# A change to a kernel

A Trainium2 kernel in Tile for eight cores. Each change is traced through the code before it is run; then its result is given, and at the end why.

## The reference

~~~python
import numpy as np
import jax
import jax.numpy as jnp
def _softmax(x, axis=-1):
    return jax.nn.softmax(x, axis=axis)
def _gelu(x):
    return jax.nn.gelu(x, approximate=True)
def _silu(x):
    return jax.nn.silu(x)
def _sigmoid(x):
    return jax.nn.sigmoid(x)
def _layernorm(x, axis=-1, eps=1e-05):
    m = jnp.mean(x, axis=axis, keepdims=True)
    v = jnp.var(x, axis=axis, keepdims=True)
    return (x - m) / jnp.sqrt(v + eps)
def _scatter_add(tgt, idx, src, axis=0):
    return tgt.at[idx].add(src)
def _segment_sum(src, seg, n):
    return jax.ops.segment_sum(src, seg, n)
kernel_name = 'mk_seq_postln_d1_jaxref_r8_d2a7df'
def setup_float32(seed: int=0):
    np.random.seed(seed)
    _w = jnp.asarray
    def _L0_attn_setup():
        import jax, jax.numpy as jnp
        import numpy as np
        B, N, DIM = (2, 256, 128)
        H = 16
        HD = DIM // H
        key = jax.random.key(0)
        ks = jax.random.split(key, 4)
        x = jax.random.normal(ks[0], (B, N, DIM), dtype=jnp.float32)
        w_qkv = jax.random.normal(ks[1], (DIM, 3 * DIM), dtype=jnp.float32) / np.sqrt(DIM)
        w_proj = jax.random.normal(ks[2], (DIM, DIM), dtype=jnp.float32) / np.sqrt(DIM)
        b_proj = jax.random.normal(ks[3], (DIM,), dtype=jnp.float32) * 0.01
        return {'x': x, 'w_qkv': w_qkv, 'w_proj': w_proj, 'b_proj': b_proj}
    _L0_attn_in = _L0_attn_setup()
    def _L0_ffn_setup():
        import jax, jax.numpy as jnp
        import numpy as np
        D_MODEL = 128
        H_SHARED = 256
        H_ROUTED = 128
        N_EXPERTS = 8
        TOP_K = 2
        key = jax.random.key(0)
        ks = jax.random.split(key, 8)
        B, T = (2, 256)
        sc_d = 1.0 / np.sqrt(D_MODEL)
        sc_hs = 1.0 / np.sqrt(H_SHARED)
        sc_hr = 1.0 / np.sqrt(H_ROUTED)
        return {'x': jax.random.normal(ks[0], (B, T, D_MODEL), dtype=jnp.float32), 'router_w': jax.random.normal(ks[1], (N_EXPERTS, D_MODEL), dtype=jnp.float32) * sc_d, 'router_bias': jnp.zeros((N_EXPERTS,), dtype=jnp.float32), 'sw1': jax.random.normal(ks[2], (D_MODEL, H_SHARED), dtype=jnp.float32) * sc_d, 'sw3': jax.random.normal(ks[3], (D_MODEL, H_SHARED), dtype=jnp.float32) * sc_d, 'sw2': jax.random.normal(ks[4], (H_SHARED, D_MODEL), dtype=jnp.float32) * sc_hs, 'ew1': jax.random.normal(ks[5], (N_EXPERTS, D_MODEL, H_ROUTED), dtype=jnp.float32) * sc_d, 'ew2': jax.random.normal(ks[6], (N_EXPERTS, H_ROUTED, D_MODEL), dtype=jnp.float32) * sc_hr}
    _L0_ffn_in = _L0_ffn_setup()
    _d = {'L0_attn_x': _L0_attn_in['x'], 'L0_attn_w_qkv': _L0_attn_in['w_qkv'], 'L0_attn_w_proj': _L0_attn_in['w_proj'], 'L0_attn_b_proj': _L0_attn_in['b_proj'], 'L0_ffn_router_w': _L0_ffn_in['router_w'], 'L0_ffn_router_bias': _L0_ffn_in['router_bias'], 'L0_ffn_sw1': _L0_ffn_in['sw1'], 'L0_ffn_sw3': _L0_ffn_in['sw3'], 'L0_ffn_sw2': _L0_ffn_in['sw2'], 'L0_ffn_ew1': _L0_ffn_in['ew1'], 'L0_ffn_ew2': _L0_ffn_in['ew2']}
    _x0 = _d['L0_attn_x']
    _d['L0_attn_x'] = jax.random.normal(jax.random.fold_in(jax.random.key(0), 1), (8, 1024, 128), dtype=_x0.dtype)
    del _x0
    return _d
def reference_float32(L0_attn_x, L0_attn_w_qkv, L0_attn_w_proj, L0_attn_b_proj, L0_ffn_router_w, L0_ffn_router_bias, L0_ffn_sw1, L0_ffn_sw3, L0_ffn_sw2, L0_ffn_ew1, L0_ffn_ew2):
    def _L0_attn_ref(x, w_qkv, w_proj, b_proj):
        import jax, jax.numpy as jnp
        import numpy as np
        B, N, DIM = (2, 256, 128)
        H = 16
        HD = DIM // H
        b, n, c = x.shape
        scale = HD ** (-0.5)
        qkv = jnp.einsum('bnc,cd->bnd', x, w_qkv)
        qkv = qkv.reshape(b, n, 3, H, HD).transpose(2, 0, 3, 1, 4)
        q, k, v = (qkv[0], qkv[1], qkv[2])
        q = q * scale
        attn = jnp.einsum('bhnd,bhmd->bhnm', q, k)
        attn = jax.nn.softmax(attn, axis=-1)
        out = jnp.einsum('bhnm,bhmd->bhnd', attn, v)
        out = out.transpose(0, 2, 1, 3).reshape(b, n, c)
        return jnp.einsum('bnc,cd->bnd', out, w_proj) + b_proj
    def _L0_ffn_ref(x, router_w, router_bias, sw1, sw3, sw2, ew1, ew2):
        import jax, jax.numpy as jnp
        import numpy as np
        D_MODEL = 128
        H_SHARED = 256
        H_ROUTED = 128
        N_EXPERTS = 8
        TOP_K = 2
        B, T, C = x.shape
        xf = x.reshape(-1, C)
        shared_out = jax.nn.silu(xf @ sw1) * (xf @ sw3) @ sw2
        s = jax.nn.sigmoid((xf @ router_w.T).astype(jnp.float32))
        sel_scores = s + router_bias.astype(jnp.float32)
        _, topk_idx = jax.lax.top_k(sel_scores, TOP_K)
        s_sel = jnp.take_along_axis(s, topk_idx, axis=1)
        denom = s_sel.sum(axis=1, keepdims=True)
        gates = jnp.where(denom > 1e-09, s_sel / (denom + 1e-09), 1.0 / TOP_K).astype(x.dtype)
        one_hot = jax.nn.one_hot(topk_idx, N_EXPERTS, dtype=x.dtype)
        comb = jnp.einsum('nke,nk->ne', one_hot, gates)
        h = jax.nn.gelu(jnp.einsum('nd,edh->neh', xf, ew1), approximate=False)
        y = jnp.einsum('neh,ehd->ned', h, ew2)
        routed_out = jnp.einsum('ned,ne->nd', y, comb)
        return (shared_out + routed_out).reshape(B, T, C)
    x = L0_attn_x
    x = _layernorm(x + _L0_attn_ref(x, L0_attn_w_qkv, L0_attn_w_proj, L0_attn_b_proj), axis=-1)
    x = _layernorm(x + _L0_ffn_ref(x, L0_ffn_router_w, L0_ffn_router_bias, L0_ffn_sw1, L0_ffn_sw3, L0_ffn_sw2, L0_ffn_ew1, L0_ffn_ew2), axis=-1)
    return x
_drawn_inputs = setup_float32
def setup_float32(seed=0):
    import zlib
    import numpy as np
    out = dict(_drawn_inputs(seed))
    spreads = {'L0_ffn_router_bias': (0.0, 0.1)}
    factors = {}
    for name, (base, spread) in spreads.items():
        noise = np.random.default_rng([zlib.crc32(name.encode()), seed]).standard_normal(out[name].shape)
        drawn = base * np.exp(spread * noise) if base else spread * noise
        out[name] = jnp.asarray(drawn.astype(out[name].dtype))
    for name, factor in factors.items():
        out[name] = (out[name] * factor).astype(out[name].dtype)
    return out
def setup_inputs():
    return {k: jnp.asarray(v).astype(jnp.bfloat16) for k, v in setup_float32(0).items()}
def reference(**inputs):
    out = reference_float32(**{k: v.astype(jnp.float32) for k, v in inputs.items()})
    return jax.tree.map(lambda v: v.astype(jnp.bfloat16), out)
~~~

## The kernel

This version passes the check below. Lines that stand in the diff are not repeated here, as marked.

~~~python
import concourse.tile as tile
from concourse import bass, mybir
from concourse.masks import make_identity
from concourse.kernels.custom_comms.mesh import tile_mesh_allgather_device
BF = mybir.dt.bfloat16
F32 = mybir.dt.float32
I32 = mybir.dt.int32
I16 = mybir.dt.int16
ACTF = mybir.ActivationFunctionType
OP = mybir.AluOpType
ET = mybir.EngineType
# ... lines 12 to 18 stand in the diff
QS = (HD ** -0.5) * LOG2E * 128.0
# ... lines 20 to 25 stand in the diff
def kernel(tc, ins, outs):
    nc = tc.nc
    out = outs[0]
# ... lines 29 to 43 stand in the diff
        nc.scalar.dma_start(out=W[:], in_=ins["L0_attn_w_qkv"][:, :])
        nc.sync.dma_start(out=X[:, 4:8, :], in_=xr[:, 4:8, :])
        rw8 = cp.tile([8, 128], BF, name="rw8")
# ... lines 47 to 65 stand in the diff
        identf = cp.tile([128, 128], F32, name="identf")
        make_identity(nc, identf[:])
# ... lines 68 to 76 stand in the diff
        nc.gpsimd.memset(VB[:], PB)
        xT = cp.tile([128, 8, 128], BF, name="xT")
        xTf = xT[:].rearrange("c t p -> c (t p)")
        QT = cp.tile([128, 4, NT], BF, name="QT")
        Qd = cp.tile([128, NT], BF, name="Qd")
        KT = cp.tile([128, NT], BF, name="KT")
        hsel = cp.tile([128, 4], F32, name="hsel")
        nc.vector.tensor_reduce(
            out=hsel[:], in_=identf[:].rearrange("p (g j d) -> p j g d", g=4, j=4), axis=mybir.AxisListType.XY, op=OP.add)
        qsel = cp.tile([128, 1], F32, name="qsel")
        nc.vector.tensor_scalar(out=qsel[:], in0=hsel[:, 0:1], scalar1=QS, scalar2=None, op0=OP.mult)
        def xpose(hf, pool, tag):
            xps = pool.tile([128, 4, 128], BF, name="xps", tag=tag)
            for t in range(4):
                nc.tensor.transpose(xps[:, t, :], X[:, hf * 4 + t, :], ident[:])
            return xps
        def proj_qk(p, qk, half):
            nc.tensor.matmul(p, lhsT=W[:, qk * 128:qk * 128 + 128], rhs=xTf[:, half * 512:half * 512 + 512], start=True, stop=True)
        def misc_k1():
            p = psd.tile([128, 512], F32, name="k1", tag="d")
            proj_qk(p[:], 1, 1)
            nc.vector.tensor_copy(out=KT[:, 512:1024], in_=p[:])
        def mask_q(half, j0):
            c = slice(half * 512, half * 512 + 512)
            for j in range(j0, 4):
                nc.gpsimd.tensor_scalar(out=QT[:, j, c], in0=Qd[:, c], scalar1=hsel[:, j:j + 1], scalar2=1.0, op0=OP.mult, op1=OP.mult)
        def misc_q1():
            p = psd.tile([128, 512], F32, name="q1", tag="d")
# ... lines 105 to 114 stand in the diff
            nc.gpsimd.tensor_scalar(out=VB[:, k, :, 0:8], in0=Va[:, k, :, 0:8], scalar1=PB, scalar2=1.0, op0=OP.mult, op1=OP.mult)
        def misc_rw():
            rwp = psd.tile([128, 8], BF, name="rwp", tag="d")
            nc.tensor.transpose(rwp[:], rw8[:], ident[0:8, 0:8])
# ... lines 119 to 125 stand in the diff
            for t in range(n):
                nc.vector.bn_stats(out=st[:, t, :], in_=y[:, t, :])
            for t in range(n):
                nc.vector.bn_aggr(out=mv[:, t, :], in_=st[:, t, :])
# ... lines 130 to 140 stand in the diff
        def newbank(shape, dt, name):
# ... lines 142 to 193 stand in the diff
            nc.vector.tensor_tensor(out=sel[:], in0=s[:], in1=rbf[:].unsqueeze(1).to_broadcast([128, T, E]), op=OP.add)
# ... lines 195 to 274 stand in the diff
                nc.vector.tensor_copy(out=cts[:], in_=ctp[:])
                cbd = dr.tile([T * E, 128], BF, name="cbd" + sx)
# ... lines 277 to 305 stand in the diff
            b, j, kg, g = slot
            t0, T = BLOCKS[b]
            r, w = 4 // T, T * 128
            R = slice(32 * g, 32 * g + 32)
            for kk in range(r):
                kt = kg * r + kk
                nc.tensor.matmul(
                    dst[:, kk * w:kk * w + w], lhsT=KT[R, kt * 128:kt * 128 + 128],
                    rhs=QT[R, j, t0 * 128:t0 * 128 + w], start=True, stop=True)
        def dve_exp(td):
            ib = dp.tile([128, 512], I16, name="ib")
            nc.vector.tensor_scalar(out=ib[:], in0=td[:], scalar1=16256.0, scalar2=0.0, op0=OP.add, op1=OP.max)
            mb = dp.tile([128, 512], I16, name="mb")
            nc.vector.tensor_scalar(out=mb[:], in0=ib[:], scalar1=0x7F, scalar2=0x3F80, op0=OP.bitwise_and, op1=OP.bitwise_or)
            eb = dp.tile([128, 512], I16, name="eb")
            nc.vector.tensor_scalar(out=eb[:], in0=ib[:], scalar1=0x7F80, scalar2=None, op0=OP.bitwise_and)
            em = dp.tile([128, 512], BF, name="em")
            nc.vector.tensor_tensor(out=em[:], in0=ib[:].bitcast(BF), in1=mb[:].bitcast(BF), op=OP.mult)
            return [(VA, em), (VB, eb[:].bitcast(BF))]
        avt = {}
        cnt = {}
        need = {}
        def avs(items):
            for (b, j, kg, g), rhs_list in items:
                t0, T = BLOCKS[b]
                r, w = 4 // T, T * 128
                if (b, j) not in avt:
                    avt[(b, j)] = pav.tile([128, 512], F32, name="avt", tag="av")
                A = avt[(b, j)]
                for n, (V, P) in enumerate(rhs_list):
                    for kk in range(r):
                        c = cnt.get((b, j, g), 0)
                        cnt[(b, j, g)] = c + 1
                        first, final = c == 0, c == need[(b, j, g)] - 1
                        cw = w if first or final else 256
                        for c0 in range(0, w, cw):
                            nc.tensor.matmul(
                                A[32 * g:32 * g + 32, c0:c0 + cw], lhsT=V[:, kg * r + kk, 4 * g + j, :],
                                rhs=P[:, kk * w + c0:kk * w + c0 + cw],
                                start=first, stop=final, tile_position=(0, 32 * g))
        def finish_group(b, j):
            t0, T = BLOCKS[b]
            w = T * 128
            A = avt.pop((b, j))
            As = wp.tile([128, 512], BF, name="As")
            nc.vector.tensor_copy(out=As[:, 0:w], in_=A[:, 0:w])
            return As
        def finish_group2(b, j, As):
            t0, T = BLOCKS[b]
            tp = pav.tile([128, T, 4, 32], BF, name="tp", tag="av")
            for t in range(T):
                nc.tensor.transpose(tp[:, t, :, :].rearrange("p g d -> p (g d)"), As[:, t * 128:t * 128 + 128], ident[:])
            rec = wp.tile([128, T, 4, 1], F32, name="rec" + str(T))
            nc.vector.reciprocal(out=rec[:], in_=tp[:, :, :, 8:9])
            nc.vector.tensor_tensor(
                out=O[:, t0:t0 + T, :, :].rearrange("p t (g j) d -> p t j g d", j=4)[:, :, j], in0=tp[:, :, :, 0:8],
                in1=rec[:].to_broadcast([128, T, 4, 8]), op=OP.mult)
# ... lines 363 to 379 stand in the diff
                t = psa.tile([128, 3, 512], F32, name="sc", tag="s")
                for u, slot in enumerate(slots):
                    score(t[:, u, :], slot)
# ... lines 383 to 468 stand in the diff
                    same = [it for it in avq if it[1][0:2] == key]
                    avq = [it for it in avq if it[1][0:2] != key]
                    avs([(it[1], it[2]) for it in same])
# ... lines 472 to 492 stand in the diff
~~~

## The check

Each version is built for the chip and then run in the instruction-level simulator with its race detector on. The run must end, and the outputs must be finite and agree with the reference within bounds. A version can fail by a data race, a semaphore race, a deadlock, NaN or inf, wrong values, a read of memory that it has not written, or a refusal by the build. The simulator fills memory that was never written with NaN and refuses most reads of bytes that still belong to an earlier tile. Tile gives a tile its slot at its first write; tiles of one tag take their slots in the order in which the code first writes them, while other ready work may be reordered; a deadlock over slots is found when the kernel is built.

## Change 1, to the kernel above

~~~diff
--- before.py
+++ after.py
@@ -12,7 +12,7 @@
 NT = 1024
 H = 16
 HD = 8
-D = 128
+D_ = 128
 E = 8
 LOG2E = 1.4426950408889634
 LN2 = 0.6931471805599453
@@ -20,6 +20,8 @@
 ESC = LN2 / 128.0
 PA = 0.33203125
 PB = 0.66796875
+STEP = 1.335
+INF = 1.0e9
 BLOCKS = [(0, 4), (4, 2), (6, 2)]
 def input_shard_spec():
     return {"L0_attn_x": (("core_a", "core_b", "hbm"), None, None)}
@@ -29,15 +31,15 @@
     x = ins["L0_attn_x"]
     with (
         tc.sbuf_pool(name="const", bufs=1) as cp,
-        tc.sbuf_pool(name="pp", bufs=7) as pp,
-        tc.sbuf_pool(name="dp", bufs=4) as dp,
+        tc.sbuf_pool(name="pp", bufs=8) as pp,
+        tc.sbuf_pool(name="dp", bufs=6) as dp,
         tc.sbuf_pool(name="work", bufs=2) as wp,
         tc.psum_pool(name="psd", bufs=1) as psd,
         tc.psum_pool(name="pav", bufs=1) as pav,
         tc.tile_pool(name="dr", bufs=2, space=bass.MemoryType.DRAM) as dr,
-        tc.manual_schedule(engines={ET.PE, ET.Activation}),
+        tc.manual_schedule(engines={ET.PE, ET.Activation, ET.DVE}),
     ):
-        X = cp.tile([128, 8, D], BF, name="X")
+        X = cp.tile([128, 8, D_], BF, name="X")
         xr = x[0].rearrange("(p t) c -> p t c", t=8)
         W = cp.tile([128, 384], BF, name="W")
         nc.sync.dma_start(out=X[:, 0:4, :], in_=xr[:, 0:4, :])
@@ -47,19 +49,19 @@
         nc.sync.dma_start(out=rw8[:], in_=ins["L0_ffn_router_w"][:, :])
         rbias = cp.tile([128, 8], BF, name="rbias")
         nc.sync.dma_start(out=rbias[:], in_=ins["L0_ffn_router_bias"][:].unsqueeze(0).to_broadcast([128, 8]))
-        bproj = cp.tile([1, D], BF, name="bproj")
+        bproj = cp.tile([1, D_], BF, name="bproj")
         nc.sync.dma_start(out=bproj[:], in_=ins["L0_attn_b_proj"][:].unsqueeze(0))
-        Wp = cp.tile([128, D], BF, name="Wp")
+        Wp = cp.tile([128, D_], BF, name="Wp")
         nc.sync.dma_start(out=Wp[:], in_=ins["L0_attn_w_proj"][:, :])
         sw1 = cp.tile([128, 256], BF, name="sw1")
         nc.sync.dma_start(out=sw1[:], in_=ins["L0_ffn_sw1"][:, :])
         sw3 = cp.tile([128, 256], BF, name="sw3")
         nc.sync.dma_start(out=sw3[:], in_=ins["L0_ffn_sw3"][:, :])
-        sw2 = cp.tile([128, 2, D], BF, name="sw2")
+        sw2 = cp.tile([128, 2, D_], BF, name="sw2")
         nc.sync.dma_start(out=sw2[:], in_=ins["L0_ffn_sw2"].rearrange("(k p) d -> p k d", p=128))
         ew1 = cp.tile([128, E, 128], BF, name="ew1")
         nc.sync.dma_start(out=ew1[:], in_=ins["L0_ffn_ew1"].rearrange("e d h -> d e h"))
-        ew2 = cp.tile([128, E, D], BF, name="ew2")
+        ew2 = cp.tile([128, E, D_], BF, name="ew2")
         nc.sync.dma_start(out=ew2[:], in_=ins["L0_ffn_ew2"].rearrange("e h d -> h e d"))
         ident = cp.tile([128, 128], BF, name="ident")
         make_identity(nc, ident[:])
@@ -68,9 +70,9 @@
         ones1 = cp.tile([1, 128], BF, name="ones1")
         nc.vector.memset(ones1[:], 1.0)
         mhalf = cp.tile([128, 4], F32, name="mhalf")
-        nc.gpsimd.memset(mhalf[:], -0.5)
+        nc.vector.memset(mhalf[:], -0.5)
         Va = cp.tile([128, 8, H, 32], BF, name="Va")
-        nc.gpsimd.memset(Va[:], 1.0)
+        nc.vector.memset(Va[:], 1.0)
         VA = cp.tile([128, 8, H, 32], BF, name="VA")
         VB = cp.tile([128, 8, H, 32], BF, name="VB")
         nc.gpsimd.memset(VA[:], PA)
@@ -105,10 +107,12 @@
             proj_qk(p[:], 0, 1)
             nc.vector.tensor_scalar(out=Qd[:, 512:1024], in0=p[:], scalar1=QS, scalar2=None, op0=OP.mult)
             mask_q(1, 0)
-        def misc_v(hf):
+        def misc_v1():
             vps = psd.tile([128, 4, 128], F32, name="vps", tag="d")
             for t in range(4):
-                nc.tensor.matmul(vps[:, t, :], lhsT=xT[:, hf * 4 + t, :], rhs=W[:, 256:384], start=True, stop=True)
+                nc.tensor.matmul(vps[:, t, :], lhsT=xT[:, 4 + t, :], rhs=W[:, 256:384], start=True, stop=True)
+            evac_v(1, vps)
+        def evac_v(hf, vps):
             k = slice(hf * 4, hf * 4 + 4)
             nc.vector.tensor_copy(out=Va[:, k, :, 0:8], in_=vps[:].rearrange("p t (h d) -> p t h d", h=H))
             nc.gpsimd.tensor_scalar(out=VA[:, k, :, 0:8], in0=Va[:, k, :, 0:8], scalar1=PA, scalar2=1.0, op0=OP.mult, op1=OP.mult)
@@ -119,7 +123,7 @@
             nc.vector.tensor_copy(out=rwT[:], in_=rwp[:])
             nc.vector.tensor_copy(out=rbf[:], in_=rbias[:])
         O = cp.tile([128, 8, H, HD], BF, name="O")
-        def layernorm(dst, y, n):
+        def ln_stats(y, n):
             st = wp.tile([128, n, 6], F32, name="ln_st")
             mv = wp.tile([128, n, 2], F32, name="ln_mv")
             rs = wp.tile([128, n], F32, name="ln_rs")
@@ -130,11 +134,21 @@
             ve = wp.tile([128, n], F32, name="ln_ve")
             nc.gpsimd.tensor_scalar(out=ve[:], in0=mv[:, :, 1], scalar1=1.0, scalar2=1e-5, op0=OP.mult, op1=OP.add)
             nc.gpsimd.tensor_tensor(out=rs[:], in0=ve[:], in1=mhalf[:, 0:n], op=OP.pow)
+            return mv, rs
+        def ln_apply(dst, y, n, mr):
+            mv, rs = mr
             for t in range(n):
                 nc.vector.tensor_scalar(
                     out=dst[:, t, :], in0=y[:, t, :], scalar1=mv[:, t, 0:1], scalar2=rs[:, t:t + 1],
                     op0=OP.subtract, op1=OP.mult,
                 )
+        clock = [0]
+        dve_t = [0.0]
+        def D(c, after=0.0):
+            dve_t[0] = max(dve_t[0], after, clock[0] * STEP + 0.3) + c
+            return dve_t[0]
+        def PEnow():
+            return (clock[0] + 1) * STEP + 0.6
         banks = [(psd, "d")]
         rot = [0]
         gp = []
@@ -142,52 +156,66 @@
             rot[0] += 1
             pool, tag = banks[rot[0] % len(banks)]
             return pool.tile(shape, dt, name=name, tag=tag)
-        def ffn(t0, T, mode):
+        inject = []
+        def ffn(t0, T, tail):
             N = T * 128
-            ds = lambda i: bass.ts(i, 128)
-            sx = str(T)
-            sb = f"_{t0}"
-            def bank(shape, dt, name):
-                return newbank(shape, dt, name)
+            ts = lambda i: bass.ts(i, 128)
+            sx, sb = str(T), f"_{t0}"
+            bank = newbank
             atp = bank([128, T, 128], BF, "atp")
             for t in range(T):
                 nc.tensor.transpose(atp[:, t, :], O[:, t0 + t, :, :].rearrange("p h d -> p (h d)"), ident[:])
             aT = wp.tile([128, T, 128], BF, name="aT" + sx)
             nc.vector.tensor_copy(out=aT[:], in_=atp[:])
-            yield 1, 2, 0.2 * T
-            yp = bank([128, T, D], F32, "yp")
+            e = D(0.06 + 0.07 * T, PEnow())
+            yield e, e + 0.2, True
+            yp = bank([128, T, D_], F32, "yp")
             for t in range(T):
                 nc.tensor.matmul(yp[:, t, :], lhsT=ident[:], rhs=X[:, t0 + t, :], start=True, stop=False)
                 nc.tensor.matmul(yp[:, t, :], lhsT=ones1[:], rhs=bproj[:], start=False, stop=False)
                 nc.tensor.matmul(yp[:, t, :], lhsT=aT[:, t, :], rhs=Wp[:], start=False, stop=True)
-            y1 = wp.tile([128, T, D], F32, name="y1" + sx, bufs=1)
-            layernorm(y1, yp, T)
-            yield 4, 4, 0.5 * T + 0.3
+            y1 = wp.tile([128, T, D_], F32, name="y1" + sx, bufs=1)
+            mr = ln_stats(yp, T)
+            e = D(0.28 * T, PEnow() + 0.2 * T)
+            yield INF, e + 0.55 + 0.17 * T, False
+            ln_apply(y1, yp, T, mr)
+            e = D(0.32 * T)
+            yield e, e + 0.1, True
             ytp = bank([128, T, 128], F32, "ytp")
             for t in range(T):
                 nc.tensor.transpose(ytp[:, t, :], y1[:, t, :], identf[:])
             yT = wp.tile([128, N], BF, name="yT" + sb, bufs=1)
-            yTf = wp.tile([128, T, 128], F32, name="yTf" + sx, bufs=1)
             yL = wp.tile([128, T, 128], BF, name="yL" + sx, bufs=1)
-            if mode == "tail":
+            yT3 = yT[:].rearrange("d (t p) -> d t p", t=T)
+            if tail:
                 nc.scalar.copy(yT[:], ytp[:].rearrange("d t p -> d (t p)"))
-                nc.vector.tensor_tensor(out=yL[:], in0=ytp[:], in1=yT[:].rearrange("d (t p) -> d t p", t=T), op=OP.subtract)
-                yield 0, 0, 0
+                nc.vector.tensor_tensor(out=yL[:], in0=ytp[:], in1=yT3, op=OP.subtract)
+                yield
             else:
+                yTf = wp.tile([128, T, 128], F32, name="yTf" + sx, bufs=1)
                 nc.vector.tensor_copy(out=yTf[:], in_=ytp[:])
                 nc.gpsimd.tensor_copy(out=yT[:], in_=yTf[:].rearrange("d t p -> d (t p)"))
-                nc.gpsimd.tensor_tensor(out=yL[:], in0=yTf[:], in1=yT[:].rearrange("d (t p) -> d t p", t=T), op=OP.subtract)
-                yield 1, 4, 0.2 * T
+                nc.gpsimd.tensor_tensor(out=yL[:], in0=yTf[:], in1=yT3, op=OP.subtract)
+                e = D(0.06 + 0.14 * T, PEnow())
+                yield e, e + 0.3 + 0.55 * T, True
             rp = bank([128, T, E], F32, "rp")
             for t in range(T):
-                nc.tensor.matmul(rp[:, t, :], lhsT=yT[:, t * 128:t * 128 + 128], rhs=rwT[:], start=True, stop=False)
+                nc.tensor.matmul(rp[:, t, :], lhsT=yT[:, ts(t)], rhs=rwT[:], start=True, stop=False)
                 nc.tensor.matmul(rp[:, t, :], lhsT=yL[:, t, :], rhs=rwT[:], start=False, stop=True)
-            if mode == "tail":
-                yield 0, 0, 0
+            if tail:
+                aps = [bank([128, N], F32, "ap_") for _ in range(2)]
+                for k in range(2):
+                    nc.tensor.matmul(aps[k][:], lhsT=sw1[:, ts(k)], rhs=yT[:], start=True, stop=True)
             else:
-                yield 2, 1, 0
+                yield INF, PEnow() - 0.7, False
             th = wp.tile([128, T, E], F32, name="th" + sx)
             nc.scalar.activation(out=th[:], in_=rp[:], func=ACTF.Tanh, scale=0.5)
+            if tail:
+                tas = []
+                for k in range(2):
+                    ta = wp.tile([128, N], F32, name="tat" + sx)
+                    nc.scalar.activation(out=ta[:], in_=aps[k][:], func=ACTF.Tanh, scale=0.5)
+                    tas.append(ta)
             s = wp.tile([128, T, E], F32, name="s" + sx)
             nc.vector.tensor_scalar(out=s[:], in0=th[:], scalar1=0.5, scalar2=0.5, op0=OP.mult, op1=OP.add)
             sel = wp.tile([128, T, E], F32, name="sel" + sx)
@@ -195,80 +223,84 @@
             top = wp.tile([128, T, 8], F32, name="top" + sx)
             for t in range(T):
                 nc.vector.max(out=top[:, t, :], in_=sel[:, t, :])
+            SH = wp.tile([128, 2, N], BF, name="SH" + sb, bufs=1)
+            us = []
+            def sh1(k, ap_, ta):
+                u = wp.tile([128, N], F32, name="u" + sx)
+                nc.vector.scalar_tensor_tensor(out=u[:], in0=ta[:], scalar=1.0, in1=ap_[:], op0=OP.add, op1=OP.mult)
+                us.append(u)
+            def sh2(k):
+                bp = bank([128, N], F32, "bp")
+                nc.tensor.matmul(bp[:], lhsT=sw3[:, ts(k)], rhs=yT[:], start=True, stop=True)
+                nc.vector.scalar_tensor_tensor(out=SH[:, k, :], in0=us[k][:], scalar=0.5, in1=bp[:], op0=OP.mult, op1=OP.mult)
+            if tail:
+                sh1(0, aps[0], tas[0])
             nc.vector.memset(top[:, :, 2:8], -3.0e38)
             rep = wp.tile([128, T, E], F32, name="rep" + sx)
             for t in range(T):
                 nc.vector.match_replace(out=rep[:, t, :], in_to_replace=top[:, t, :], in_values=sel[:, t, :], imm_value=-3.3e38)
+            if tail:
+                sh1(1, aps[1], tas[1])
             mask = wp.tile([128, T, E], F32, name="mask" + sx)
             nc.vector.tensor_tensor(out=mask[:], in0=rep[:], in1=sel[:], op=OP.not_equal)
             gs = wp.tile([128, T, E], F32, name="gs" + sx)
             nc.vector.tensor_tensor(out=gs[:], in0=mask[:], in1=s[:], op=OP.mult)
             den = wp.tile([128, T], F32, name="den" + sx)
             nc.vector.tensor_reduce(out=den[:], in_=gs[:], axis=mybir.AxisListType.X, op=OP.add)
-            ok = wp.tile([128, T], F32, name="ok" + sx)
-            nc.vector.tensor_scalar(out=ok[:], in0=den[:], scalar1=1e-9, scalar2=None, op0=OP.is_gt)
+            if tail:
+                sh2(0)
             de = wp.tile([128, T], F32, name="de" + sx)
             nc.vector.tensor_scalar(out=de[:], in0=den[:], scalar1=1e-9, scalar2=None, op0=OP.add)
+            hh = wp.tile([128, T], F32, name="hh" + sx)
+            nc.vector.tensor_scalar(out=hh[:], in0=den[:], scalar1=1e-9, scalar2=0.5, op0=OP.is_le, op1=OP.mult)
             rc = wp.tile([128, T], F32, name="rc" + sx)
             nc.vector.reciprocal(out=rc[:], in_=de[:])
-            nc.vector.tensor_tensor(out=rc[:], in0=rc[:], in1=ok[:], op=OP.mult)
-            hh = wp.tile([128, T], F32, name="hh" + sx)
-            nc.vector.tensor_scalar(out=hh[:], in0=ok[:], scalar1=-0.5, scalar2=0.5, op0=OP.mult, op1=OP.add)
+            if tail:
+                sh2(1)
+            rg = wp.tile([128, T], F32, name="rg" + sx)
+            nc.vector.scalar_tensor_tensor(out=rg[:], in0=den[:], scalar=1e-9, in1=rc[:], op0=OP.is_gt, op1=OP.mult)
             c1 = wp.tile([128, T, E], F32, name="c1" + sx)
-            nc.vector.tensor_tensor(out=c1[:], in0=gs[:], in1=rc[:].unsqueeze(2).to_broadcast([128, T, E]), op=OP.mult)
-            c2 = wp.tile([128, T, E], F32, name="c2" + sx)
-            nc.vector.tensor_tensor(out=c2[:], in0=mask[:], in1=hh[:].unsqueeze(2).to_broadcast([128, T, E]), op=OP.mult)
+            for t in range(T):
+                nc.vector.tensor_scalar(out=c1[:, t, :], in0=s[:, t, :], scalar1=rg[:, t:t + 1], scalar2=hh[:, t:t + 1], op0=OP.mult, op1=OP.add)
             comb = wp.tile([128, T, E], BF, name="comb" + sb)
-            nc.vector.tensor_tensor(out=comb[:], in0=c1[:], in1=c2[:], op=OP.add)
-            yield 1, 2, 2.5
-            SH = wp.tile([128, 2, N], BF, name="SH" + sb, bufs=1)
-            def sh0(k):
-                ap_ = bank([128, N], F32, "ap_")
-                nc.tensor.matmul(ap_[:], lhsT=sw1[:, k * 128:k * 128 + 128], rhs=yT[:], start=True, stop=True)
-                return ap_
-            def sh1(ap_):
-                ta = wp.tile([128, N], F32, name="ta" + sx, bufs=1)
-                nc.scalar.activation(out=ta[:], in_=ap_[:], func=ACTF.Tanh, scale=0.5)
-                u = wp.tile([128, N], F32, name="u" + sx)
-                nc.vector.scalar_tensor_tensor(out=u[:], in0=ta[:], scalar=1.0, in1=ap_[:], op0=OP.add, op1=OP.mult)
-                return u
-            def sh2(k, u):
-                bp = bank([128, N], F32, "bp")
-                nc.tensor.matmul(bp[:], lhsT=sw3[:, k * 128:k * 128 + 128], rhs=yT[:], start=True, stop=True)
-                nc.vector.scalar_tensor_tensor(out=SH[:, k, :], in0=u[:], scalar=0.5, in1=bp[:], op0=OP.mult, op1=OP.mult)
+            nc.vector.tensor_tensor(out=comb[:], in0=c1[:], in1=mask[:], op=OP.mult)
             G = wp.tile([128, E, N], BF, name="G" + sb, bufs=1)
             GC = wp.tile([128, E, N], BF, name="GC" + sb, bufs=1)
-            per = 1024 // N
-            def gelu(e0):
-                hp = gp[0].tile([128, per, N], F32, name="hp" + sx, tag="s")
-                for i in range(per):
+            def gelu_mm(e0, n, pool):
+                hp = pool.tile([128, n, N], F32, name="hp" + sx, tag="s")
+                for i in range(n):
                     nc.tensor.matmul(hp[:, i, :], lhsT=ew1[:, e0 + i, :], rhs=yT[:], start=True, stop=True)
-                nc.scalar.activation(out=G[:, e0:e0 + per, :], in_=hp[:], func=ACTF.Gelu)
-            if mode == "tail":
+                return hp
+            def gelu_act(e0, n, hp):
+                nc.scalar.activation(out=G[:, e0:e0 + n, :], in_=hp[:], func=ACTF.Gelu)
+            if tail:
+                per = 1024 // N
                 for e0 in range(0, E, per):
-                    gelu(e0)
-                us = [sh1(sh0(k)) for k in range(2)]
-                for k in range(2):
-                    sh2(k, us[k])
-                yield 0, 0, 0
+                    gelu_act(e0, per, gelu_mm(e0, per, gp[0]))
+                yield
                 pe = 4 // T
-                for e in range(0, E, pe):
+                for e0 in range(0, E, pe):
                     cb = bank([128, pe, T, 128], F32, "cb")
                     for q in range(pe):
                         for t in range(T):
-                            nc.tensor.matmul(cb[:, q, t, :], lhsT=comb[:, t, e + q:e + q + 1].to_broadcast([128, 128]), rhs=ident[:], start=True, stop=True)
+                            nc.tensor.matmul(cb[:, q, t, :], lhsT=comb[:, t, e0 + q:e0 + q + 1].to_broadcast([128, 128]), rhs=ident[:], start=True, stop=True)
                     nc.vector.tensor_tensor(
-                        out=GC[:, e:e + pe, :], in0=G[:, e:e + pe, :], in1=cb[:].rearrange("m q t p -> m q (t p)"), op=OP.mult)
+                        out=GC[:, e0:e0 + pe, :], in0=G[:, e0:e0 + pe, :], in1=cb[:].rearrange("m q t p -> m q (t p)"), op=OP.mult)
             else:
-                us = []
+                e = D(2.6 + 0.25 * T, PEnow() - 0.4)
+                yield clock[0] * STEP + 1.0, PEnow(), True
                 for k in range(2):
-                    ap_ = sh0(k)
-                    yield 3, 1, 0
-                    us.append(sh1(ap_))
-                    yield 2, 2, 0.15 * T
-                for k in range(2):
-                    sh2(k, us[k])
-                    yield 1, 2, 0.15 * T
+                    ap_ = bank([128, N], F32, "ap_")
+                    nc.tensor.matmul(ap_[:], lhsT=sw1[:, ts(k)], rhs=yT[:], start=True, stop=True)
+                    yield INF, PEnow() - 0.7, False
+                    ta = wp.tile([128, N], F32, name="ta" + sx, bufs=1)
+                    nc.scalar.activation(out=ta[:], in_=ap_[:], func=ACTF.Tanh, scale=0.5)
+                    sh1(k, ap_, ta)
+                    e = D(0.06 + 0.14 * T, PEnow() - 0.3)
+                    yield e, e + 0.1, True
+                    sh2(k)
+                    e = D(0.06 + 0.14 * T, PEnow())
+                    yield e, e, True
                 ctp = bank([T * E, 128], BF, "ctp")
                 nc.tensor.transpose(ctp[:], comb[:].rearrange("p t e -> p (t e)"), ident[:])
                 cts = wp.tile([T * E, 128], BF, name="cts" + sx)
@@ -277,29 +309,45 @@
                 nc.sync.dma_start(out=cbd[:], in_=cts[:])
                 cbs = wp.tile([128, T, E, 128], BF, name="cbs" + sb, bufs=1)
                 nc.sync.dma_start(out=cbs[:].rearrange("q t e p -> q (t e) p"), in_=cbd[:].unsqueeze(0).to_broadcast([128, T * E, 128]))
-                yield "late"
-                for e0 in range(0, E, per):
-                    gelu(e0)
-                    for e in range(e0, e0 + per):
-                        eng = nc.gpsimd if e % 2 else nc.vector
-                        eng.tensor_tensor(out=GC[:, e, :].rearrange("h (t p) -> h t p", t=T), in0=G[:, e, :].rearrange("h (t p) -> h t p", t=T), in1=cbs[:, :, e, :], op=OP.mult)
-                    yield "gelu"
-            op_ = bank([128, T, D], F32, "op_")
-            for t in range(T):
-                nc.tensor.matmul(op_[:, t, :], lhsT=yT[:, ds(t)], rhs=ident[:], start=True, stop=False)
+                e = D(0.14, PEnow())
+                yield e, e, False
+                done = []
+                per = 1536 // N
+                groups = [(e0, min(per, E - e0)) for e0 in range(0, E, per)]
+                yield "gelu"
+                for e0, n in groups:
+                    inject.append((lambda e0=e0, n=n: gelu_mm(e0, n, psa_pool[0]), lambda hp, e0=e0, n=n: (gelu_act(e0, n, hp), done.append(clock[0] * STEP))))
+                while len(done) < len(groups):
+                    yield 0.0, 0.0, False
+                for e0 in range(E):
+                    eng = nc.gpsimd if e0 % 2 else nc.vector
+                    eng.tensor_tensor(out=GC[:, e0, :].rearrange("h (t p) -> h t p", t=T), in0=G[:, e0, :].rearrange("h (t p) -> h t p", t=T), in1=cbs[:, :, e0, :], op=OP.mult)
+                e = max(D(4 * (0.07 + 0.067 * T), done[-1] + 1.4), done[-1] + 1.6 + 1.1 * T)
+                yield 0.0, e, True
+            op_ = bank([128, T, D_], F32, "op_")
+            for t in range(T):
+                nc.tensor.matmul(op_[:, t, :], lhsT=yT[:, ts(t)], rhs=ident[:], start=True, stop=False)
                 for k in range(2):
-                    nc.tensor.matmul(op_[:, t, :], lhsT=SH[:, k, ds(t)], rhs=sw2[:, k, :], start=False, stop=False)
-                for e in range(E):
-                    nc.tensor.matmul(op_[:, t, :], lhsT=GC[:, e, ds(t)], rhs=ew2[:, e, :], start=False, stop=(e == E - 1))
-            zo = wp.tile([128, T, D], BF, name="zo" + sb)
-            layernorm(zo, op_, T)
-            ev = wp.tile([128, 8, T * D], BF, name="ev" + sb, bufs=1)
+                    nc.tensor.matmul(op_[:, t, :], lhsT=SH[:, k, ts(t)], rhs=sw2[:, k, :], start=False, stop=False)
+                for e0 in range(E):
+                    nc.tensor.matmul(op_[:, t, :], lhsT=GC[:, e0, ts(t)], rhs=ew2[:, e0, :], start=False, stop=(e0 == E - 1))
+                if not tail and t < T - 1:
+                    yield INF, 0.0, False
+            zo = wp.tile([128, T, D_], BF, name="zo" + sb)
+            mr = ln_stats(op_, T)
+            if not tail:
+                e = D(0.28 * T, PEnow() + 0.6)
+                yield INF, e + 0.55 + 0.17 * T, False
+            ln_apply(zo, op_, T, mr)
+            e = D(0.32 * T)
+            ev = wp.tile([128, 8, T * D_], BF, name="ev" + sb, bufs=1)
             tile_mesh_allgather_device(
                 tc, ev[:], zo[:].rearrange("p t c -> p (t c)"), "R p f -> S p R f", replica_groups=[list(range(8))])
             nc.sync.dma_start(
                 out=out.rearrange("r (p t) c -> p r t c", t=8)[:, :, t0:t0 + T, :],
                 in_=ev[:].rearrange("p r (t c) -> p r t c", t=T))
-            yield 0
+            if not tail:
+                yield e, INF, False
         stream = [(b, j, kg, g) for b in range(len(BLOCKS)) for j in range(4) for kg in range(2 * BLOCKS[b][1]) for g in range(4)]
         left = list(stream)
         def score(dst, slot):
@@ -363,17 +411,19 @@
         rwT = cp.tile([128, 8], BF, name="rwT")
         rbf = cp.tile([128, 8], F32, name="rbf")
         gens = []
+        psa_pool = []
         with tc.psum_pool(name="psa", bufs=2) as psa:
+            psa_pool.append(psa)
             inflight = []
-            pos = [0]
-            debt = [0.0]
-            psd_free = [0]
+            psd_free = [0.0]
             for slot in stream:
                 q = (slot[0], slot[1], slot[3])
                 need[q] = need.get(q, 0) + 4 // BLOCKS[slot[0]][1]
-            def extra(slot):
-                need[(slot[0], slot[1], slot[3])] += 4 // BLOCKS[slot[0]][1]
             def prefetch(use_dve):
+                if inject:
+                    mm, act = inject.pop(0)
+                    inflight.append((None, act, mm()))
+                    return
                 if not left:
                     return
                 slots = [left.pop(0) for _ in range(min(3, len(left)))]
@@ -383,86 +433,100 @@
                 dv = []
                 if use_dve and len(left) > 6:
                     slot = left.pop(0)
-                    extra(slot)
+                    need[(slot[0], slot[1], slot[3])] += 4 // BLOCKS[slot[0]][1]
                     td = psd.tile([128, 512], F32, name="sd", tag="d")
                     score(td[:], slot)
                     dv.append((slot, dve_exp(td)))
-                    debt[0] += 1.35
+                    e = D(0.6, PEnow() - 0.1)
+                    psd_free[0] = e
+                    dv.append(D(0.8))
                 inflight.append((slots, t, dv))
-            x0 = xpose(0, psd, "d")
-            nc.vector.tensor_copy(out=xT[:, 0:2, :], in_=x0[:, 0:2, :])
-            nc.scalar.copy(xT[:, 2:4, :], x0[:, 2:4, :])
-            lead = psa.tile([128, 3, 512], F32, name="lead", tag="s")
-            proj_qk(lead[:, 0, :], 0, 0)
-            proj_qk(lead[:, 1, :], 1, 0)
-            nc.vector.tensor_scalar(out=QT[:, 0, 0:512], in0=lead[:, 0, :], scalar1=qsel[:], scalar2=None, op0=OP.mult)
-            nc.scalar.copy(KT[:, 0:512], lead[:, 1, :])
-            nc.vector.tensor_scalar(out=Qd[:, 0:512], in0=lead[:, 0, :], scalar1=QS, scalar2=None, op0=OP.mult)
+            xa = psd.tile([128, 2, 128], BF, name="xa", tag="d")
+            xb = pav.tile([128, 2, 128], BF, name="xb", tag="av")
+            for t in range(2):
+                nc.tensor.transpose(xa[:, t, :], X[:, t, :], ident[:])
+            for t in range(2):
+                nc.tensor.transpose(xb[:, t, :], X[:, 2 + t, :], ident[:])
+            nc.vector.tensor_copy(out=xT[:, 0:2, :], in_=xa[:])
+            nc.scalar.copy(xT[:, 2:4, :], xb[:])
+            lq = psa.tile([128, 512], F32, name="lq", tag="s")
+            lk = psa.tile([128, 512], F32, name="lk", tag="s")
+            proj_qk(lq[:], 0, 0)
+            proj_qk(lk[:], 1, 0)
+            nc.vector.tensor_scalar(out=QT[:, 0, 0:512], in0=lq[:], scalar1=qsel[:], scalar2=None, op0=OP.mult)
+            nc.scalar.copy(KT[:, 0:512], lk[:])
+            x1 = xpose(1, pav, "av")
+            v0 = psd.tile([128, 4, 128], F32, name="v0", tag="d")
+            for t in range(4):
+                nc.tensor.matmul(v0[:, t, :], lhsT=xT[:, t, :], rhs=W[:, 256:384], start=True, stop=True)
+            nc.vector.tensor_scalar(out=Qd[:, 0:512], in0=lq[:], scalar1=QS, scalar2=None, op0=OP.mult)
+            prefetch(False)
+            evac_v(0, v0)
+            nc.vector.tensor_copy(out=xT[:, 4:8, :], in_=x1[:])
             mask_q(0, 1)
             prefetch(False)
-            x1 = xpose(1, pav, "av")
-            nc.vector.tensor_copy(out=xT[:, 4:8, :], in_=x1[:])
-            misc_v(0)
-            prefetch(False)
-            pend = [misc_k1, lambda: misc_v(1), misc_rw, misc_q1]
+            dve_t[0] = 0.8
+            pend = [misc_k1, misc_v1, misc_q1, misc_rw]
             avq = []
             fin = []
-            hold = 0
+            hold = 0.0
             i = -1
             while inflight:
                 i += 1
+                clock[0] = i
                 slots, sc, dv = inflight.pop(0)
-                n = len(slots)
-                P = pp.tile([128, 3, 512], BF, name="P")
-                nc.scalar.activation(out=P[:, 0:n, :], in_=sc[:, 0:n, :], func=ACTF.Exp, scale=ESC)
-                for u, slot in enumerate(slots):
-                    avq.append((i + 1, slot, [(Va, P[:, u, :])]))
-                for slot, rhs in dv:
-                    avq.append((i + 2, slot, rhs))
-                debt[0] = max(0.0, debt[0] - 1.33)
-                misc = None
-                if pend:
-                    misc = pend[0]
+                if slots is None:
+                    sc(dv)
                 else:
+                    n = len(slots)
+                    P = pp.tile([128, 3, 512], BF, name="P")
+                    nc.scalar.activation(out=P[:, 0:n, :], in_=sc[:, 0:n, :], func=ACTF.Exp, scale=ESC)
+                    for u, slot in enumerate(slots):
+                        avq.append((0.0, slot, [(Va, P[:, u, :])]))
+                    if dv:
+                        avq.append((dv[1], dv[0][0], dv[0][1]))
+                pe_t = (i + 1) * STEP
+                def run(bank_turn):
                     for gn in gens:
-                        if gn[0] != "late" and gn[0] <= i:
-                            misc = gn
-                            break
-                prefetch(misc is None and debt[0] < 1.0 and psd_free[0] <= i)
-                while fin and (fin[0][0] <= i or not inflight):
+                        if gn[1] <= (pe_t if bank_turn else i * STEP + 0.2) and gn[2] == bank_turn and (not bank_turn or psd_free[0] <= pe_t):
+                            r = next(gn[0])
+                            if r == "gelu":
+                                gn[1], gn[2] = (0.0, False) if gelu_ok(gn) else (INF, "gelu")
+                                continue
+                            if r[0] > 0.0:
+                                psd_free[0] = r[0]
+                            gn[1], gn[2] = r[1], r[2]
+                def gelu_ok(gn):
+                    if gn is gens[-1] and len(gens) == 2:
+                        gens[0][1], gens[0][2] = 0.0, False
+                        return True
+                    return False
+                run(False)
+                want = not any(gn[2] is True and gn[1] <= pe_t + STEP for gn in gens) and not pend
+                prefetch(want and dve_t[0] <= pe_t + 0.5 and psd_free[0] <= pe_t + 0.1)
+                while fin and (fin[0][0] <= pe_t or not inflight):
                     _, b, j, As = fin.pop(0)
                     finish_group2(b, j, As)
-                    hold = i + 2
-                    debt[0] += 0.4
+                    hold = D(0.35, PEnow() - 0.1)
                     if j == 3 and b < 2:
-                        gens.append([i + 3, ffn(BLOCKS[b][0], BLOCKS[b][1], "late")])
-                if i >= hold and not fin and avq:
+                        gens.append([ffn(BLOCKS[b][0], BLOCKS[b][1], False), hold + 0.1, True])
+                if pe_t >= hold and not fin and avq:
                     key = avq[0][1][0:2]
                     same = [it for it in avq if it[1][0:2] == key]
-                    closing = any(it[1][0:2] != key for it in avq) or not inflight
-                    ready = [it for it in same if it[0] <= i or not inflight]
+                    closing = any(it[1][0:2] != key for it in avq) or not left
+                    ready = [it for it in same if it[0] <= pe_t or not inflight]
                     if inflight:
-                        ready = ready[:8]
+                        ready = ready[:7]
                     avq = [it for it in avq if not any(it is x for x in ready)]
                     avs([(it[1], it[2]) for it in ready])
-                    if len(ready) == len(same) and closing:
-                        b, j = key
-                        assert all(cnt[(b, j, g)] == need[(b, j, g)] for g in range(4))
-                        fin.append((i + 1, b, j, finish_group(b, j)))
-                        debt[0] += 0.7
-                if misc is not None and (psd_free[0] <= i or not pend):
-                    if pend:
-                        pend.pop(0)()
-                        psd_free[0] = i + 1
-                        debt[0] += 0.7
-                    else:
-                        r = next(misc[1])
-                        if r == "late":
-                            misc[0] = r
-                        else:
-                            psd_free[0] = i + r[0]
-                            misc[0] = i + r[1]
-                            debt[0] += r[2]
+                    if len(ready) == len(same) and closing and all(cnt[key + (g,)] == need[key + (g,)] for g in range(4)):
+                        As = finish_group(*key)
+                        e = D(0.06 + 0.14 * BLOCKS[key[0]][1], PEnow() + 0.5)
+                        fin.append((e, key[0], key[1], As))
+                if pend and psd_free[0] <= pe_t:
+                    pend.pop(0)()
+                    psd_free[0] = D(0.65, PEnow())
+                run(True)
             while avq or fin:
                 if avq:
                     key = avq[0][1][0:2]
@@ -472,21 +536,13 @@
                     fin.append((0, key[0], key[1], finish_group(*key)))
                 _, b, j, As = fin.pop(0)
                 finish_group2(b, j, As)
-                if j == 3 and b < 2:
-                    gens.append([0, ffn(BLOCKS[b][0], BLOCKS[b][1], "late")])
-            for gn in gens:
-                while gn[0] != "late":
-                    gn[0] = next(gn[1])
         with (
             tc.psum_pool(name="pg", bufs=2) as pg,
             tc.psum_pool(name="pt", bufs=2) as pt,
         ):
             gp.append(pg)
             banks[:] = [(psd, "d"), (pav, "av"), (pt, "t"), (pt, "t")]
-            bf = ffn(BLOCKS[2][0], BLOCKS[2][1], "tail")
-            la, lb = [gn[1] for gn in gens]
-            for gen in (la, la, bf, la, bf, la, lb, bf, bf, lb, bf, la, bf, lb):
-                next(gen, None)
-            for gen in (la, lb, bf):
-                for _ in gen:
-                    pass
+            bf = ffn(BLOCKS[2][0], BLOCKS[2][1], True)
+            for gen in [bf] + [gn[0] for gn in gens]:
+                for r in gen:
+                    assert r != "gelu"
~~~

### Trace

1. Hunks in order.
 - `D`→`D_`, `STEP`, `INF`: constants.
 - Pools: `pp` 8, `dp` 6 buffers; DVE joins `manual_schedule`.
 - `mhalf` and `Va` memsets move to VectorE.
 - `misc_v` splits into `misc_v1` and `evac_v`; `layernorm` splits into `ln_stats` and `ln_apply`.
 - A build-time clock: `D`, `PEnow`, `dve_t`, `clock`.
 - `ffn`: yields of (bank free, next time, bank turn); gates rewritten; gelu groups go through `inject` into `psa`.
 - `prefetch`, prologue (`xa`, `xb`, `lq`, `lk`, `x1`, `v0`), main loop, `closing`, drain and tail order.

2. PSUM. `psd` 1 bank + `pav` 1 + `psa` 2×3 = 8. `hp` with N=512 is at most 3×2 KiB; with N=256 it is 6×1 KiB = 6 KiB, again 3 banks, and each matmul stays in one bank. The tail has `pg` 2×2 + `pt` 2 + 2 = 8. This fits.

3. Prologue. `lq` and `lk` take the two "s" slots. The first `prefetch(False)` takes the slot of `lq` or `lk`, and the readers of both (`QT` and `Qd`; `KT`) are emitted before it. `x1` follows `xb` in "av", and `v0` follows `xa` in "d"; the readers of both predecessors are emitted earlier. `KT[:, 512:1024]` is first needed by slot 16 (kg 4), prefetched at i=3, and `misc_k1` is emitted at i=0. This closes.

4. Gates. `c1 = s*rg + hh`, then times `mask`. With den > 1e-9, `hh` = 0 and `rg` = rc, giving s·rc on the mask. Otherwise `rg` = 0 and `hh` = 0.5. This matches the reference.

5. The psd bank across yields. `yp`, `rp`, `ap_` and a partial `op_` stay live across a yield. Each of those yields gives `INF` for `psd_free`, and bank-turn steps and `prefetch` both test it. No other main-loop tile enters "d" in between.

6. Group closing. Question: can a (b, j) group have all its slots multiplied without `finish_group` being called? The lines are `closing = any(it[1][0:2] != key for it in avq) or not left` and `if len(ready) == len(same) and closing and all(...)`. If the last slot of a key leaves `avq` while no slot of the next key is there, `closing` is false. The next iteration then takes the next key from `avq[0]`. So it matters whether a prefetch batch ends exactly on a key boundary while `avq` is drained. Block 0 has 8·4 = 32 slots per key, so the first boundary is 32.

7. Counting batches. Two prologue prefetches give 6 slots. Iteration i prefetches batch i+2, which is popped two iterations later.
 - `pend` timing, `dve_t` = 0.8. i=0: `psd_free` = 1.935+0.65 = 2.585 ≤ 2.67. i=1: 3.92 ≤ 4.005. i=2: 5.255 ≤ 5.34. i=3: `misc_rw`, giving 6.59.
 - During i=0..3 `pend` is nonempty at the prefetch, so `want` is false: 4×3 slots, total 18.
 - i=4: `pe_t` = 6.675; 6.59 ≤ 7.175 and 6.59 ≤ 6.775, so a DVE slot is added: total 22. `D(0.6, 7.175)` = 7.775, then `D(0.8)` = 8.575.
 - i=5: 8.575 ≤ 8.51 is false: 3, total 25.
 - i=6: 8.575 ≤ 9.845, DVE slot: total 29. `dve_t` = 9.845+1.4 = 11.245.
 - i=7: limit 10.68+0.5 = 11.18, and 11.245 exceeds it: 3, total 32.
 Batch 9 is therefore slots 29, 30, 31. Slot 31 is (0, 0, 7, 3), the last of key (0, 0).

8. Is `avq` drained by then? `hold` is 0.0 and `fin` is empty, at most 4 entries arrive per iteration, and `ready[:7]` takes them all. The DVE entry of batch 8 is due at 11.245 and is popped at i=8 with `pe_t` = 12.015, so it is ready. At i=9 `avq` holds exactly the three entries of batch 9. They are all issued and `avq` becomes empty. No other key is present and `left` is not empty, so `closing` is False although `cnt` equals `need`. `finish_group(0, 0)` is not called.

9. Can a later line recover it? At i=10 `avq` has slots 32 to 35, key (0, 1). `key = avq[0][1][0:2]` never becomes (0, 0) again, and the drain `while avq or fin` also takes keys only from `avq`. So `avt[(0, 0)]` stays in the dictionary and its PSUM tile is never copied out.

10. Does this deadlock "av" instead? Tile's release depends on recorded accessors. The (0, 0) tile's last accessors are its matmuls, all before the first write of the (0, 1) tile. With no later reader the slot can be released, so no wait cycle follows from this.

11. Later boundaries. With nothing closed the rhythm stays 4, 3: i=8 gives 36, and on to 60 at i=15 and 64 at i=16. Boundary 64 aligns too; the last slot's due time 17·STEP+1.9 = 24.595 is below 25.365 at its pop, so (0, 1) is lost as well. At i=26 the total goes from 95 to 99, which straddles 96, so (0, 2) closes at i=28. Its pause builds a backlog. Batch 37 straddles 128, so (0, 3) closes and, with j == 3, the first `ffn` generator is appended. (1, 0) then closes out of a backlog at i=42.

12. What the missing calls leave. `finish_group2` is the only printed writer of `O`, and for j it writes only heads 4g+j. For block 0 the j=0 and j=1 heads of `O[:, 0:4]` are never written; no memset of `O` is printed. `ffn` on block 0 transposes `O[:, t0 + t, :, :]` over all 16 heads. `O` is in the const pool with one buffer, so those bytes are never-written SBUF, filled with NaN. The transpose on TensorE takes those bytes from `O`, so the NaN reaches `atp`.

13. Remaining places. The tail runs `[bf]` first with `assert r != "gelu"`. That needs (1, 3) to close early enough for the second generator to reach its gelu step before `inflight` empties, and all gelu groups to be injected. The schedule past i=42 was not worked through, so a build-time assertion is possible but not shown. The DVE order itself follows emission order, and each in-loop reader follows its writer.

14. Weighing. The skipped groups (0, 0) and (0, 1) follow from build-time arithmetic, with margins of 0.065, and do not depend on engine timing. They leave half of block 0's attention heads unwritten. The forecast is that the build completes and NaN appears in block 0's attention projection. A report as an unwritten read is the near alternative, and the tail assertion is a lesser one.

Verdict before the run: it produces NaN or inf (chance of passing: 8 in 100).

### Result

The version produced NaN or inf.

~~~text
concourse.bass_interp.WorkerFailure: Worker process crashed during simulation: 1 (exit code 1), 2 (exit code 1), 3 (exit code 1), 4 (exit code 1), 5 (exit code 1), 6 (exit code 1), 7 (exit code 1), 8 (exit code 1)
Worker 1 raised bass_rust.NonfiniteError: atp_977 has 32768 nan elements, 50%
(The other workers' errors are in this exception's `raised`, and on stderr.)
~~~

## Trying a fix

Steps 8 and 12 found this: `atp_977 has 32768 nan elements, 50%` matches the j=0 and j=1 heads of a [128, 4, 128] tile, left unwritten by skipped closings. Repair: close on `cnt` equal to `need` alone, reading unstarted `g` as zero, because dropping `closing` exposes missing keys.

~~~diff
--- before.py
+++ after.py
@@ -514,5 +514,4 @@
                     key = avq[0][1][0:2]
                     same = [it for it in avq if it[1][0:2] == key]
-                    closing = any(it[1][0:2] != key for it in avq) or not left
                     ready = [it for it in same if it[0] <= pe_t or not inflight]
                     if inflight:
@@ -520,5 +519,5 @@
                     avq = [it for it in avq if not any(it is x for x in ready)]
                     avs([(it[1], it[2]) for it in ready])
-                    if len(ready) == len(same) and closing and all(cnt[key + (g,)] == need[key + (g,)] for g in range(4)):
+                    if len(ready) == len(same) and all(cnt.get(key + (g,), 0) == need[key + (g,)] for g in range(4)):
                         As = finish_group(*key)
                         e = D(0.06 + 0.14 * BLOCKS[key[0]][1], PEnow() + 0.5)
~~~

`need` holds every stream slot from the start, so equality means a finished key; (0, 0) closes at i=9 and (0, 1) at i=18. Recounting the clock appends the second generator at i=59 and its gelu groups enter `inject` at i=78, the iteration that pops the last score batch. That margin is one iteration, and a miscount would end in the tail assertion or an endless `yield`. Numerical faults behind the NaN also remain possible. Chance of passing: 82 in 100.

The patched version passed the check.

The pass confirms that the patch cures the fault: each key now closes once its counts are complete, and the build got past the tail assertion and the wait in `ffn`. It adds no order and gives up no part of the change. The recounted i=59 and i=78, and the one-iteration margin, are not shown by a pass. The patched version was not run on a chip. The reason given for reading unstarted `g` as zero is not right. When `len(ready) == len(same)` holds, the key's g = 0 has been counted, and while that count is short of `need`, `all` stops there before it looks up a `g` that has not started; the default in `cnt.get` is only a precaution, and removing `closing` is what cures the fault.

## Why change 1 failed

A group may be closed when its own count is complete, whatever else is queued. The code gives this rule: `need` counts every stream slot before the loop, and a DVE slot's extra is added before its matmuls, so equality means that nothing of the key is outstanding. In the kernel before change 1 entries were due at `i + 1` or later, so the next batch was already in `avq` when a key's last slots were issued. On a chip (not run) the harm would remain: the code omits half of block 0's attention heads, and whatever bytes SBUF holds there would be used.

The trace in hindsight. The forecast was right. Steps 6 to 9 decided it, and step 12 carried it to `atp`. The totals, the `dve_t` limits and the margin of 0.065 hold when recounted. The message names no group; the recount gives (0, 0) and (0, 1), and two lost groups account for exactly half of the tile. Reaching simulation settled step 10, since no slot deadlock was found at build, and step 13's open doubt, since the assertion did not fire. The pass of the patched version shows that no second fault was hidden behind the NaN in this check.

To carry over. When a change to a build-time scheduler lets queued work issue in the same iteration, check that a group's completion test does not depend on the next group's entries already being queued, and count batches to a group boundary by hand.
